# A change to a kernel

A Trainium2 kernel in raw Bass. Each change is traced through the code before it is run; then its result is given, and at the end why.

## The inputs

From the reference program:

~~~python
kernel_name = 'mk_recurrent_d2_jaxref_r8_4ec2f4'
~~~

The reference program's inputs, by name, type and shape:

~~~text
L0_attn_x: float32 [16, 512, 128]
L0_attn_w_att_val: float32 [16, 8, 8]
L0_attn_wv_w: float32 [128, 128]
L0_attn_wv_b: float32 [128]
L0_attn_out_w: float32 [128, 128]
L0_attn_out_b: float32 [128]
L0_ffn_W1: float32 [8, 128, 512]
L0_ffn_W2: float32 [8, 512, 128]
L0_ffn_Wg: float32 [128, 8]
L0_ffn_bg: float32 [8]
L1_attn_wq: float32 [128, 128]
L1_attn_wk: float32 [128, 128]
L1_attn_wv: float32 [128, 128]
L1_attn_wgq: float32 [128, 64]
L1_attn_wgk: float32 [128, 64]
L1_attn_wgv: float32 [128, 64]
L1_attn_r_out_w: float32 [64, 128]
L1_attn_gate_local_w: float32 [16, 8]
L1_attn_gate_remote_w: float32 [16, 8]
L1_attn_w_out: float32 [128, 128]
L1_ffn_wqkv: float32 [2, 128, 1536]
L1_ffn_q_scale: float32 [2, 64]
L1_ffn_k_scale: float32 [2, 64]
L1_ffn_wo: float32 [2, 512, 128]
L1_ffn_ln_g: float32 [2, 128]
L1_ffn_ln_b: float32 [2, 128]
L1_ffn_w1: float32 [2, 128, 682]
L1_ffn_b1: float32 [2, 682]
L1_ffn_w2: float32 [2, 341, 128]
L1_ffn_b2: float32 [2, 128]
~~~

## The kernel

This version passes the check below. Parts that the changes do not touch are left out, as marked.

~~~python
from contextlib import ExitStack
import numpy as np
import concourse.bass as bass
from concourse import mybir
ALU = mybir.AluOpType
ACT = mybir.ActivationFunctionType
AX = mybir.AxisListType
F32 = mybir.dt.float32
BF16 = mybir.dt.bfloat16
I32 = mybir.dt.int32
P = 128
B, T, E = 16, 512, 128
NT = T // P
H0, D0 = 16, 8
NX, HX = 8, 512
XC = HX // P
WIN = 32
LH, NL = 8, 64
POOL = T // NL
FH, FD, FW = 8, 64, 64
INNER = FH * FD
HID = int(E * 4 * 2 / 3)
HC = [(c, min(P, HID - c)) for c in range(0, HID, P)]
DEPTH = 2
UNITS = FH // 2 * NT
SPLIT = 3
STACK = SPLIT * SPLIT * D0
ROWS = STACK + 2
G = H0 // 4
LKEYS = P + WIN
FKEYS = P + FW
EPS = 1e-5
MASKED = -1e30
A_FIRST, A_MAX, A_PROJ, A_END, A_NEXT = 0, 13, 139, 173, 176
A_GROUP = (15, 37, 60, 84)
A_EXPERT = (110, 117, 124, 131, 144, 151, 158, 165)
EARLY = 4
A_KNOTS = (0, 15, 37, 60, 84, 108, 124, 140, 156, 172, 200)
PACE = (1, 10, 30, 50, 70, 88, 110, 140, 170, 200, 250)
B_AT = 9
LAYER = 110
LAYER_AT = B_AT + 79
UNIT = 1.8
QKV = 7
HEAD_SCALE = float(D0) ** -0.5
QK_SCALE = 8.0
RSQRT_MAGIC = float(0x5F3759DF)
def shape_constants():
    bf = mybir.dt.np(BF16)
    c = {"ident": np.eye(P, dtype=np.float32), "ident_bf": np.eye(P, dtype=np.float32).astype(bf)}
    c["ones_bf"] = np.ones((2, 8 * T), np.float32).astype(bf)
    q, k = np.arange(P)[:, None], np.arange(LKEYS)[None, :] - WIN
    c["win_q"] = np.where((k > q - WIN) & (k <= q), 0.0, MASKED)
# ... lines 54 to 59 left out
    t = np.arange(T).reshape(NT, P).T[:, :, None]
    lat = np.arange(NL)
    c["lat_q"] = np.where(lat[None, None, :] <= t // POOL, 0.0, MASKED).reshape(P, NT * NL)
    c["lat_k"] = np.where((np.arange(P) % NL)[:, None] <= np.arange(T)[None, :] // POOL, 0.0, MASKED)
    for n in ("win_q", "win_k", "band_q", "band_k", "lat_q", "lat_k"):
        c[n] = c[n].astype(np.float32).astype(bf)
    c["blocks"] = np.kron(np.eye(H0), np.ones((D0, 1))).astype(np.float32)
    sel = np.zeros((P, FH, P), np.float32)
    for h in range(FH):
# ... lines 69 to 76 left out
    sign = np.where(np.arange(FD) < FD // 2, -1.0, 1.0)
    rot = np.stack([np.cos(freq) * scale, np.sin(freq) * scale * sign,
                    np.cos(freq) / scale, np.sin(freq) / scale * sign])
    c["rotary"] = rot.reshape(4, NT, P, FD).transpose(2, 0, 1, 3).reshape(P, 4 * T // P * FD).astype(np.float32)
    return {n: np.ascontiguousarray(a) for n, a in c.items()}
class Banks:
    def __init__(self, tiles, filled, emptied, plan):
        self.tiles, self.filled, self.emptied = tiles, filled, emptied
        self.number, self.outs = {}, {}
        count = dict.fromkeys(emptied, 0)
        self.plan = [product for product, _ in plan]
        for n, (product, engines) in enumerate(plan):
            assert product not in self.number, product
            self.number[product] = n
            for e in engines:
                count[e] += 1
            self.outs[product] = {e: (emptied[e], count[e]) for e in engines}
    def bank(self, product):
        return self.tiles[self.number[product] % len(self.tiles)]
    def made(self, product):
        return self.filled, self.number[product] + 1
    def brought(self, product, engine):
        return self.outs[product][engine]
    def take(self, pe, product):
        n = self.number[product] - len(self.tiles)
        for semaphore, value in self.outs[self.plan[n]].values() if n >= 0 else ():
            pe.wait_ge(semaphore, value)
        return self.bank(product)
    def full(self, eng, product):
        eng.wait_ge(*self.made(product))
        return self.bank(product)
def paced(stream):
    for slot in stream:
        yield float(np.interp(slot, A_KNOTS, PACE))
def merge(*streams):
    heads = [next(s, None) for s in streams]
    while any(h is not None for h in heads):
        n = min((h, i) for i, h in enumerate(heads) if h is not None)[1]
        heads[n] = next(streams[n], None)
def mixer_kernel(nc, x_in, att_w, wv0T, wv0_b, wo0T, wo0_b, W1, W2, Wg, bg, wq, wk, wv, wgqk, wgv,
                 r_out, gate_l, gate_r, w_out, wqkv, q_sc, k_sc, wo, ln_g, ln_b, w1, b1, w2, b2,
                 consts, out):
    ctx = ExitStack()
    with ctx:
        def sb(name, shape, dt=F32):
            return ctx.enter_context(nc.sbuf_tensor(name, shape, dt))
        sems = []
        def sem(name):
            sems.append(ctx.enter_context(nc.semaphore(name)))
            return sems[-1]
        banks = [ctx.enter_context(nc.psum_tensor(f"bank{i}", [P, T], F32)) for i in range(8)]
        ident, ident_bf = sb("ident", [P, P]), sb("ident_bf", [P, P], BF16)
        win_q, win_k = sb("win_q", [P, LKEYS], BF16), sb("win_k", [P, LKEYS], BF16)
        band_q, band_k = sb("band_q", [P, FKEYS], BF16), sb("band_k", [P, FKEYS], BF16)
        lat_q, lat_k = sb("lat_q", [P, NT, NL], BF16), sb("lat_k", [P, T], BF16)
        blocks, pick = sb("blocks", [P, H0]), sb("pick", [P, FH, P], BF16)
        att_c, attW = sb("att_c", [P, D0]), sb("attW", [P, E])
        wv0_s, wo0_s = sb("wv0_s", [P, E]), sb("wo0_s", [P, E])
        bv0, bo0 = sb("bv0", [P, E]), sb("bo0", [P, E])
        Wg_s, bg_s = sb("Wg_s", [P, NX]), sb("bg_s", [P, NX])
        wq_s, wk_s, wv_s, w_out_s = (sb(n, [P, E]) for n in ("wq_s", "wk_s", "wv_s", "w_out_s"))
        wgqk_s, wgv_s, r_out_s = sb("wgqk_s", [P, E]), sb("wgv_s", [P, NL]), sb("r_out_s", [NL, E])
        gcol, gateW = sb("gcol", [P, 2]), sb("gateW", [P, 2, H0])
        wqkv_s, wo_s = sb("wqkv_s", [P, DEPTH, 3 * INNER]), sb("wo_s", [P, DEPTH, INNER // P, E])
        w1_s, w2_s = sb("w1_s", [P, DEPTH, 2 * HID]), sb("w2_s", [P, DEPTH, len(HC), E])
# ... lines 142 to 148 left out
        RING = 2
        Kst_a, Qst_a = sb("Kst_a", [ROWS, RING, 4, T], BF16), sb("Qst_a", [ROWS, RING, 4, T], BF16)
        V_a = sb("V_a", [P, NT, H0, D0 + 1])
        nmax_a, mparts_a = sb("nmax_a", [P, G, NT, 4]), sb("mparts_a", [P, G, NT, 2, 4])
        mhi_a, mT_a = sb("mhi_a", [P, G, NT, 4], BF16), sb("mT_a", [8, 2, T], BF16)
        PR_A = 8
# ... lines 155 to 166 left out
        xnT_b, hT = sb("xnT_b", [P, T]), sb("hT", [P, T])
        pool_b, psum_l = sb("pool_b", [P, 2, NL]), sb("psum_l", [P, 2, NL])
        V_b, V_l = sb("V_b", [P, NT, H0, D0 + 1]), sb("V_l", [P, 4, 32])
        nmax_b, mparts_b = sb("nmax_b", [P, G, NT, 4]), sb("mparts_b", [P, G, NT, 2, 4])
        mhi_b, mT_b = sb("mhi_b", [P, G, NT, 4], BF16), sb("mT_b", [8, 2, T], BF16)
        nmax_l, mhi_l = sb("nmax_l", [P, NT, LH]), sb("mhi_l", [P, NT, LH], BF16)
        mparts_l, mT_l = sb("mparts_l", [P, NT, 2, LH]), sb("mT_l", [2 * LH, T], BF16)
        PR_B = 4
        prob_b = sb("prob_b", [P, PR_B, T])
        res_b = prob_b[:, 0:3, :]
        og_b, rden_b = sb("og_b", [P, T]), sb("rden_b", [P, 32])
        loc_b, rem_b = sb("loc_b", [P, NT, E]), sb("rem_b", [P, NT, NL])
        gate_b = sb("gate_b", [P, NT, 2, H0])
        mix_b, s_b = sb("mix_b", [P, T]), sb("s_b", [P, T])
        kT = sb("kT", [P, FH // 2, 2, T])
        V_f = sb("V_f", [P, NT, FH, FD + 1])
        ss, rn = sb("ss", [P, 2, FH]), sb("rn", [P, 2, 3, 2 * FH])
        nmax_f, mhi_f = sb("nmax_f", [P, NT, FH]), sb("mhi_f", [P, NT, FH], BF16)
        mparts_f, mT_f = sb("mparts_f", [P, NT, 2, FH]), sb("mT_f", [P, T], BF16)
        rden_f = sb("rden_f", [P, 2, 2])
        AREA = RING * 4 * T + LH * (T + NL) // 2 + 3 * T
        area, used = sb("area", [P, AREA]), [0]
        def take_area(words, rows=P):
            used[0] += words
            assert used[0] <= AREA, used
            return area[0:rows, used[0] - words:used[0]]
        Kst_b, Qst_b = (take_area(RING * 4 * T // 2, ROWS).bitcast(BF16).rearrange("p (r h t) -> p r h t", r=RING, t=T)
                        for _ in range(2))
        Qst_l = take_area(LH * T // 2, ROWS).bitcast(BF16).rearrange("p (h t) -> p h t", t=T)
        Kst_l = take_area(LH * NL // 2, ROWS).bitcast(BF16).rearrange("p (h t) -> p h t", t=NL)
        assert 3 * SPLIT * T // 2 <= used[0]
        parts_b = area[:, 0:3 * SPLIT * T // 2].bitcast(BF16).rearrange("p (w c t) -> p w c t", w=3, t=T)
        qkg_b = take_area(3 * T).rearrange("p (w t) -> p w t", t=T)
        used[0] = 0
        qk_raw, sq = (take_area(4 * INNER).rearrange("p (b a n) -> p b a n", b=2, a=2) for _ in range(2))
        cosp = prob_b[:].rearrange("p r t -> p (r t)").rearrange("p (b a n) -> p b a n", b=2, a=2)
        qT = take_area(FH // 2 * T).rearrange("p (c t) -> p c t", t=T)
        used[0] = 0
        oT_f = take_area(INNER // P * T).rearrange("p (c t) -> p c t", t=T)
        gelu_f, u_f = take_area(T), take_area(len(HC) * T).rearrange("p (c t) -> p c t", t=T)
        otok_f = sb("otok_f", [P, 2, NT, P])
        qk_rot = otok_f[:].rearrange("p c t d -> p (c t d)").rearrange("p (a n) -> p a n", a=2)
        def scratch(name, shape):
            return nc.dram_tensor(name, shape, BF16, kind="Internal").ap()
        dq_a, dk_a, dm_a = scratch("dq_a", [SPLIT, P, SPLIT, T]), scratch("dk_a", [P, SPLIT, T]), scratch("dm_a", [G, 8, T])
        dq_b, dk_b, dm_b = scratch("dq_b", [SPLIT, P, SPLIT, T]), scratch("dk_b", [P, SPLIT, T]), scratch("dm_b", [G, 8, T])
        dq_l, dk_l, dm_l = scratch("dq_l", [SPLIT, 64, SPLIT, T]), scratch("dk_l", [64, SPLIT, NL]), scratch("dm_l", [16, T])
        acc_a, acc_b = banks[3], banks[7]
        s_weights, s_setup, s_zeroed = sem("weights"), sem("setup"), sem("zeroed")
        rotary = prob_a[:, 0:2, :].rearrange("p a t -> p (a t)").rearrange("p (a t d) -> p a t d", a=4, d=FD)
        with nc.Block() as block:
            @block.sync
            def _(sp):
                loads = [(ident[:], consts["ident"]), (ident_bf[:], consts["ident_bf"]),
                         (win_q[:], consts["win_q"]), (win_k[:], consts["win_k"]),
                         (band_q[:], consts["band_q"]), (band_k[:], consts["band_k"]),
                         (lat_q[:], consts["lat_q"].rearrange("p (t l) -> p t l", l=NL)), (lat_k[:], consts["lat_k"]),
                         (blocks[:], consts["blocks"]), (pick[:], consts["pick"].rearrange("p (h k) -> p h k", k=P)),
                         (rotary, consts["rotary"].rearrange("p (a t d) -> p a t d", a=4, d=FD)),
                         (att_c[:], att_w.rearrange("h d e -> (h d) e")), (wv0_s[:], wv0T), (wo0_s[:], wo0T),
                         (bv0[:], wv0_b.partition_broadcast(P)), (bo0[:], wo0_b.partition_broadcast(P)),
                         (Wg_s[:], Wg), (bg_s[:], bg.partition_broadcast(P)),
                         (wq_s[:], wq), (wk_s[:], wk), (wv_s[:], wv), (w_out_s[:], w_out),
                         (wgqk_s[:], wgqk), (wgv_s[:], wgv), (r_out_s[:], r_out),
                         (gcol[:, 0:1], gate_l.rearrange("h (d o) -> (h d) o", o=1)),
                         (gcol[:, 1:2], gate_r.rearrange("h (d o) -> (h d) o", o=1)),
                         (wqkv_s[:], wqkv.rearrange("l d n -> d l n")),
                         (wo_s[:], wo.rearrange("l (c p) d -> p l c d", p=P)),
                         (w1_s[:], w1.rearrange("l d n -> d l n")),
                         (Kst_a[STACK:ROWS, :, :, :].rearrange("p r h t -> p (r h t)"), consts["ones_bf"])]
                for l in range(DEPTH):
                    loads += [(dst[:, l:l + 1], src[l, :].rearrange("(d o) -> d o", o=1)) for dst, src in ((lng_s, ln_g), (lnb_s, ln_b))]
                    loads += [(b2_s[:, l, :], b2[l, :].partition_broadcast(P)),
                              (qks[:, l, 0, :], q_sc[l, :].partition_broadcast(P)),
                              (qks[:, l, 1, :], k_sc[l, :].partition_broadcast(P))]
                    for c, (c0, n) in enumerate(HC):
                        loads += [(w2_s[0:n, l, c, :], w2[l, c0:c0 + n, :])]
                        loads += [(b1_s[0:n, l, half, c:c + 1],
                                   b1[l, half * HID + c0:half * HID + c0 + n].rearrange("(p o) -> p o", o=1))
                                  for half in range(2)]
                for dst, src in loads:
                    sp.dma_start(dst, src).then_inc(s_weights, 16)
                sp.wait_ge(s_weights, 16 * len(loads))
                sp.sem_inc(s_setup, 1)
            @block.vector
            def _(dve):
# ... lines 253 to 262 left out
                dve.wait_ge(s_setup, 1)
                blk = blocks[:].unsqueeze(2).to_broadcast([P, H0, D0])
                nc.vector.tensor_tensor(attW[:].rearrange("p (h e) -> p h e", e=D0), blk,
                                        att_c[:].unsqueeze(1).to_broadcast([P, H0, D0]), ALU.mult)
                for g in range(2):
                    nc.vector.tensor_scalar(gateW[:, g, :], blocks[:], gcol[:, g:g + 1], None, ALU.mult)
# ... lines 269 to 278 left out
        def engine_sems(p):
            return {e: sem(f"{p}_emptied_by_{e}") for e in ("act", "dve")}
# ... lines 281 to 287 left out
        a_dve_step = sem("a_dve_step")
        b_x, b_xn, b_pool, b_split, b_spill = (sem(n) for n in ("b_x", "b_xn", "b_pool", "b_split", "b_spill"))
        b_ones, b_lstack = sem("b_ones"), sem("b_lstack")
        b_stack = [sem(f"b_stack{g}") for g in range(G)]
        b_mparts, b_mspill, b_mrow = sem("b_mparts"), [sem(f"b_mspill{g}") for g in range(G)], [sem(f"b_mrow{g}") for g in range(G)]
        b_lmparts, b_lmspill, b_lmrow = sem("b_lmparts"), sem("b_lmspill"), sem("b_lmrow")
        b_av, b_og, b_gate, b_mix = (sem(n) for n in ("b_av", "b_og", "b_gate", "b_mix"))
        b_filled, b_emptied = sem("b_filled"), engine_sems("b")
# ... lines 296 to 301 left out
        plan_head = [("xnT", ["act"]), ("xw", ["act"]), ("v", ["dve"]), ("logits", ["dve"])]
        plan_a = [(f, ["dve"]) for f in first[0]] + [(("mT", 0), ["act"])]
        def plan_experts(e0, e1):
            return sum(([(("hid", e, c), ["act"]) for c in range(XC)] + [(("y", e), ["dve"])] for e in range(e0, e1)), [])
        for g in range(G):
# ... lines 307 to 310 left out
            if g + 1 < G:
                plan_a.append((("mT", g + 1), ["act"]))
            plan_a.append((("oT", g), ["dve"]))
        plan_a += plan_experts(0, EARLY) + [("otokT", ["act"]), ("proj", ["dve"])] + plan_experts(EARLY, NX)
        bfirst = [[("first", g, t, h) for t in range(NT) for h in range(2)] for g in range(G)]
        bsecond = [[("second", g, k, h) for k in range(NT) for h in range(2)] for g in range(G)]
        plan_b = [("xnT", ["act"]), ("q", ["act"]), ("k", ["act"]), ("gqk", ["act", "dve"]),
                  ("v", ["act"]), ("gv", ["act"]), ("gates", ["act"])]
        plan_b += [(f, ["dve"]) for f in bfirst[0]] + [(("mT", 0), ["act"])]
        plan_b += [(("lfirst", t), ["dve"]) for t in range(NT)] + [("lmT", ["act"])]
        for g in range(G):
            for n in range(8):
                if g + 1 < G:
                    plan_b.append((bfirst[g + 1][n], ["dve"]))
                plan_b.append((bsecond[g][n], ["act"]))
            if g + 1 < G:
                plan_b.append((("mT", g + 1), ["act"]))
            plan_b.append((("oT", g), ["dve"]))
        plan_b += [(("lsecond", u), ["act"]) for u in range(4)] + [("loT", ["dve"]), ("remT", ["act"])]
# ... lines 330 to 352 left out
        BA = Banks(banks[0:3], a_filled, a_emptied, plan_a)
        BH = Banks(banks[0:3], h_filled, h_emptied, plan_head)
        BB = Banks(banks[4:7], b_filled, b_emptied, plan_b)
        def transposes(dst, src, n=E, inc=None):
            for t in range(NT):
                last = nc.tensor.transpose(dst[0:n, t * P:(t + 1) * P], src[:, t, :], ident[:])
            last.then_inc(inc, 1)
        def chain(eng, s):
            count = [0]
            def link(ins):
                count[0] += 1
                ins.then_inc(s, 1)
                eng.wait_ge(s, count[0])
            return link
        def rsqrt(link, v, y, t):
            link(nc.vector.tensor_scalar(y.bitcast(I32), v.bitcast(I32), 1, None, ALU.logical_shift_right))
            link(nc.vector.tensor_scalar(y.bitcast(I32), y.bitcast(I32), -1.0, RSQRT_MAGIC, ALU.mult, ALU.add))
            for _ in range(3):
                link(nc.vector.scalar_tensor_tensor(out=t, in0=v, scalar=-0.5, in1=y, op0=ALU.mult, op1=ALU.mult))
                link(nc.vector.tensor_tensor(t, t, y, ALU.mult))
                link(nc.vector.scalar_tensor_tensor(out=y, in0=t, scalar=1.5, in1=y, op0=ALU.add, op1=ALU.mult))
        def layernorm(link, src, dst, stats, mv, rs, inc):
            for t in range(NT):
                last = nc.vector.bn_stats(stats[:, t, :], src[:, t, :])
            link(last)
            for t in range(NT):
                last = nc.vector.bn_aggr(mv[:, t, :], stats[:, t, :])
            link(last)
            link(nc.vector.tensor_scalar(rs[:, 0, :], mv[:, :, 1], EPS, None, ALU.add))
            rsqrt(link, rs[:, 0, :], rs[:, 1, :], rs[:, 2, :])
            for t in range(NT):
                last = nc.vector.tensor_scalar(dst[:, t, :], src[:, t, :], mv[:, t, 0:1], rs[:, 1, t:t + 1],
                                               ALU.subtract, ALU.mult)
            last.then_inc(inc, 1)
        def split(link, src, res, parts, inc):
            link(nc.vector.tensor_copy(parts[0], src))
            link(nc.vector.tensor_tensor(res, src, parts[0], ALU.subtract))
            link(nc.vector.tensor_copy(parts[1], res))
            link(nc.vector.tensor_tensor(res, res, parts[1], ALU.subtract))
            nc.vector.tensor_copy(parts[2], res).then_inc(inc, 1)
        def split_max(link, nmax, mhi, parts, inc):
            link(nc.vector.tensor_copy(mhi, nmax))
            nc.vector.tensor_copy(parts[0], mhi)
            nc.vector.tensor_tensor(parts[1], nmax, mhi, ALU.subtract).then_inc(inc, 1)
        def spill(sp, parts_q, parts_k, dq, dk, s):
            for i in range(SPLIT):
                sp.dma_start(dq[i, :, 0:SPLIT - i, :], parts_q[:, i:SPLIT, :]).then_inc(s, 16)
                if i:
                    sp.dma_start(dq[i, :, SPLIT - i:SPLIT, :], parts_q[:, 0:i, :]).then_inc(s, 16)
            sp.dma_start(dk, parts_k).then_inc(s, 16)
        SPILLED, STACKED = 6 * 16, 6 * 16
        def load_stack(sp, dq, dk, h, n, Qst, Kst, s):
            for i in range(SPLIT):
                r = slice(i * SPLIT * D0, (i + 1) * SPLIT * D0)
                rows = slice(h * D0, (h + n) * D0)
                sp.dma_start(Qst[r, :, :], dq[i, rows].rearrange("(h d) c t -> (d c) h t", d=D0)).then_inc(s, 16)
                sp.dma_start(Kst[r, :, :], dk[rows].rearrange("(h d) c t -> (d c) h t", d=D0)).then_inc(s, 16)
        def max_to_stack(sp, mT, dm, Qst, spilled, landed):
            sp.dma_start(dm, mT).then_inc(spilled, 16)
            sp.wait_ge(spilled, 16)
            sp.dma_start(Qst[STACK:ROWS, :, :], dm.rearrange("(a h) t -> a h t", a=2)).then_inc(landed, 16)
        def a_stack_load(sp, g):
            load_stack(sp, dq_a, dk_a, 4 * g, 4, Qst_a[:, g % RING], Kst_a[:, g % RING], a_stack[g])
        def head_sync(sp, b, after_body):
            yield A_NEXT
            if after_body:
                sp.wait_ge(a_x1, 1)
            sp.dma_start(x_a[:], x_in[b, :, :].rearrange("o (n p) f -> p (o n) f", p=P)).then_inc(a_x_in, 16)
            yield A_NEXT + 12
            sp.wait_ge(a_split, 1)
            spill(sp, parts_a[:, 1], parts_a[:, 0], dq_a, dk_a, a_spill)
            sp.wait_ge(a_spill, SPILLED)
            for g in range(RING):
                a_stack_load(sp, g)
            for g in range(RING):
                sp.wait_ge(a_stack[g], STACKED)
        def a_sync(sp):
            def experts(e0, e1):
                for e in range(e0, e1):
                    yield A_EXPERT[e] - 9
                    if e >= 2:
                        sp.wait_ge(*BA.made(("y", e - 2)))
                    sp.dma_start(W1_s[:, e % 2, :], W1[e]).then_inc(a_w[e % 2], 16)
                    sp.dma_start(W2_s[:, e % 2], W2[e].rearrange("(c p) d -> p c d", p=P)).then_inc(a_w[e % 2], 16)
            for g in range(G):
                yield A_GROUP[g] - 1
                sp.wait_ge(*BA.brought(("mT", g), "act"))
                max_to_stack(sp, mT_a[:, g % 2, :], dm_a[g], Qst_a[:, g % RING], a_mspill[g], a_mrow[g])
                if g + RING < G:
                    yield A_GROUP[g] + 19
                    sp.wait_ge(*BA.made(second[g][-1]))
                    a_stack_load(sp, g + RING)
            yield from experts(0, NX)
        def head_tensor(pe, after_body):
            yield A_NEXT + 2
            pe.wait_ge(a_xn, 1)
# ... lines 449 to 462 left out
        def a_tensor(pe):
            def first_pass(g, n):
                _, _, j, t = f = first[g][n]
                if n == 0 and g >= RING:
                    pe.wait_ge(a_stack[g], STACKED)
                nc.tensor.matmul(BA.take(pe, f)[:], Qst_a[0:STACK, g % RING, j, t * P:(t + 1) * P],
                                 Kst_a[0:STACK, g % RING, j, :], start=True, stop=True).then_inc(a_filled, 1)
            def max_rows(g):
                pe.wait_ge(a_mparts, g + 1)
                transposes(BA.take(pe, ("mT", g)), mparts_a[:, g].rearrange("p t a j -> p t (a j)"), 8, a_filled)
            def values(g, k):
                pe.wait_ge(*BA.brought(("second", g, k, 3), "act"))
                if k == 0:
                    if g:
                        pe.wait_ge(a_og, g)
                for j in range(4):
                    last = nc.tensor.matmul(acc_a[32 * j:32 * j + D0 + 1, :], V_a[:, k, 4 * g + j, :],
                                            prob_a[:, (4 * k + j) % PR_A, :], start=(k == 0), stop=(k == NT - 1))
                last.then_inc(a_av, 1)
# ... lines 482 to 502 left out
            for g in range(G):
                for n in range(16):
# ... lines 505 to 509 left out
                    _, _, k, j = s = second[g][n]
                    nc.tensor.matmul(BA.take(pe, s)[:], Kst_a[:, g % RING, j, k * P:(k + 1) * P], Qst_a[:, g % RING, j, :],
                                     start=True, stop=True).then_inc(a_filled, 1)
                    if n % 4 == 1 and n > 4:
# ... lines 514 to 532 left out
        def head_scalar(act):
            yield A_NEXT + 3
            for n, product in enumerate(("xnT", "xw")):
                nc.scalar.activation(kq_a[:, n, :], BH.full(act, product)[:], ACT.Copy).then_inc(h_emptied["act"], 1)
                if n == 0:
                    yield A_NEXT + 5
        def a_scalar(act):
            def bring(product, dst, func=ACT.Copy, rows=P, **kw):
                nc.scalar.activation(dst, BA.full(act, product)[0:rows, :], func, **kw).then_inc(a_emptied["act"], 1)
            def experts(e0, e1):
                for e in range(e0, e1):
                    for c in range(XC):
                        yield A_EXPERT[e] + c
                        if c == 0:
                            if e:
                                act.wait_ge(*BA.made(("y", e - 1)))
                            else:
                                act.wait_ge(a_av, 4 * G)
                        bring(("hid", e, c), hid_a[:, c, :], ACT.Gelu_apprx_tanh)
            yield A_MAX + 1
            bring(("mT", 0), mT_a[:, 0, :], rows=8)
            for g in range(G):
                for n in range(16):
# ... lines 556 to 560 left out
                if g + 1 < G:
                    if g >= 1:
                        act.wait_ge(a_mspill[g - 1], 16)
                    bring(("mT", g + 1), mT_a[:, (g + 1) % 2, :], rows=8)
                act.wait_ge(a_av, 4 * g + 4)
                if g:
                    act.wait_ge(*BA.made(("oT", g - 1)))
                nc.scalar.activation(og_a[:], acc_a[:], ACT.Copy).then_inc(a_og, 1)
            yield from experts(0, EARLY)
# ... lines 570 to 572 left out
            yield A_END
            act.wait_ge(*BA.made("proj"))
            act.wait_ge(*BA.brought(("y", NX - 1), "dve"))
            nc.scalar.activation(th_a[:], y_a[:], ACT.Tanh, scale=0.5).then_inc(a_tanh, 1)
        def head_vector(dve, link):
# ... lines 578 to 583 left out
            nc.vector.tensor_tensor(V_a[:, :, :, 0:D0], ps[:].rearrange("p (t h d) -> p t h d", t=NT, d=D0),
                                    bv0[:].rearrange("p (h d) -> p h d", d=D0).unsqueeze(1)
                                    .to_broadcast([P, NT, H0, D0]), ALU.add).then_inc(emptied, 1)
            ps = BH.full(dve, "logits")
            nc.vector.tensor_tensor(lg_a[:], ps[:, 0:NT * NX].rearrange("p (t e) -> p t e", e=NX),
# ... lines 589 to 598 left out
            dve.wait_ge(*BH.brought("xw", "act"))
            split(link, kq_a[:], res_a, [parts_a[:, :, c, :] for c in range(SPLIT)], a_split)
        def a_vector(dve, link, beside_b):
            emptied = a_emptied["dve"]
            def first_pass(g, n):
                _, _, j, t = f = first[g][n]
                nc.vector.tensor_reduce(out=nmax_a[:, g, t, j:j + 1], in_=BA.full(dve, f)[:], op=ALU.max, axis=AX.X,
                                        negate=True).then_inc(emptied, 1)
            def max_parts(g):
                dve.wait_ge(*BA.brought(first[g][-1], "dve"))
                split_max(link, nmax_a[:, g], mhi_a[:, g], [mparts_a[:, g, :, p, :] for p in range(2)], a_mparts)
# ... lines 610 to 618 left out
                            last = nc.vector.tensor_scalar(y, src, hot, None, ALU.mult)
                        else:
                            last = nc.vector.scalar_tensor_tensor(out=y, in0=src, scalar=hot, in1=y, op0=ALU.mult, op1=ALU.add)
                    last.then_inc(emptied, 1)
            for n in range(16):
                yield A_FIRST + 0.7 * n
                first_pass(0, n)
            yield A_MAX - 1
            max_parts(0)
            for g in range(G):
                for n in range(16):
                    yield A_GROUP[g] + 1.2 * n
                    if g + 1 < G:
                        first_pass(g + 1, n)
                yield A_GROUP[g] + 19.5
                if g + 1 < G:
                    max_parts(g + 1)
                yield A_GROUP[g] + 21
                ps = BA.full(dve, ("oT", g))[:].rearrange("p (t j c) -> p t j c", t=NT, c=32)
                link(nc.vector.reciprocal(rden_a[:], ps[:, :, :, D0]))
                nc.vector.tensor_tensor(otok_a[:, :, 32 * g:32 * g + 32].rearrange("p t (j d) -> p t j d", d=D0),
                                        ps[:, :, :, 0:D0], rden_a[:].unsqueeze(3).to_broadcast([P, NT, 4, D0]),
                                        ALU.mult).then_inc(emptied, 1)
            yield from experts(0, EARLY)
            yield A_PROJ + 3
            tiles = "p (t e) -> p t e"
            ps = BA.full(dve, "proj")
            nc.vector.tensor_tensor(s_a[:].rearrange(tiles, e=E), ps[:].rearrange(tiles, e=E),
                                    bo0[:].unsqueeze(1).to_broadcast([P, NT, E]), ALU.add).then_inc(emptied, 1)
            yield from experts(EARLY, NX)
            yield A_END + 1
            dve.wait_ge(a_tanh, 1)
            link(nc.vector.scalar_tensor_tensor(out=th_a[:], in0=th_a[:], scalar=1.0, in1=y_a[:], op0=ALU.add, op1=ALU.mult))
            link(nc.vector.tensor_tensor(th_a[:], th_a[:], s_a[:], ALU.mult))
            if beside_b:
                dve.wait_ge(b_x, 1)
            nc.vector.scalar_tensor_tensor(out=x1_a[:].rearrange("p t e -> p (t e)"), in0=th_a[:], scalar=0.5,
                                           in1=x_a[:].rearrange("p t e -> p (t e)"), op0=ALU.mult, op1=ALU.add).then_inc(a_x1, 1)
        def b_sync(sp, b):
            yield 4
            sp.wait_ge(b_split, 1)
            spill(sp, parts_b[:, 0], parts_b[:, 1], dq_b, dk_b, b_spill)
            spill(sp, parts_b[0:64, 2], parts_b[64:P, 2, :, 0:NL], dq_l, dk_l, b_spill)
            sp.wait_ge(b_spill, 2 * SPILLED)
            sp.dma_start(Kst_b[STACK:ROWS].rearrange("p r h t -> p (r h t)"), consts["ones_bf"]).then_inc(b_ones, 16)
            sp.dma_start(Kst_l[STACK:ROWS].rearrange("p h t -> p (h t)"), consts["ones_bf"][:, 0:LH * NL]).then_inc(b_ones, 16)
            def stack(g):
                load_stack(sp, dq_b, dk_b, 4 * g, 4, Qst_b[:, g % RING], Kst_b[:, g % RING], b_stack[g])
            stack(0)
            load_stack(sp, dq_l, dk_l, 0, LH, Qst_l, Kst_l, b_lstack)
            stack(1)
            yield B_AT + 11
            sp.wait_ge(*BB.brought(("mT", 0), "act"))
            max_to_stack(sp, mT_b[:, 0, :], dm_b[0], Qst_b[:, 0], b_mspill[0], b_mrow[0])
            sp.wait_ge(*BB.brought("lmT", "act"))
            max_to_stack(sp, mT_l[:], dm_l, Qst_l, b_lmspill, b_lmrow)
            for g in range(G):
                if g + 1 < G:
                    yield B_AT + 23 + 12 * g
                    sp.wait_ge(*BB.made(bsecond[g][-1]))
                    if g + RING < G:
                        stack(g + RING)
                    sp.wait_ge(*BB.brought(("mT", g + 1), "act"))
                    max_to_stack(sp, mT_b[:, (g + 1) % 2, :], dm_b[g + 1], Qst_b[:, (g + 1) % RING], b_mspill[g + 1], b_mrow[g + 1])
            yield LAYER_AT + LAYER * DEPTH + 4
            sp.wait_ge(b_out, 1)
            sp.dma_start(out[b, :, :].rearrange("o (n p) f -> p (o n) f", p=P), x_f[:]).then_inc(b_stored, 16)
            sp.wait_ge(b_stored, 16)
        def b_gpsimd(pool):
            yield 0
            nc.gpsimd.tensor_copy(x_b[:], x1_a[:]).then_inc(b_x, 1)
            for l in range(DEPTH):
                for t in range(NT):
                    yield LAYER_AT + LAYER * l + QKV * max(t - 1, 0) + t % 2 + 0.5
                    n = NT * l + t
                    pool.wait_ge(*BB.brought(("fk", l, t), "act"))
                    pool.wait_ge(f_sq, n + 1)
                    raw = qk_raw[:, t % 2].rearrange("p a (h d) -> p a h d", d=FD)
                    sin = sq[:, t % 2].rearrange("p a (h d) -> p a h d", d=FD)
                    for a in range(2):
                        for lo in (0, FD // 2):
                            hi = FD // 2 - lo
                            last = nc.gpsimd.tensor_tensor(
                                sin[:, a, :, lo:lo + 32], raw[:, a, :, hi:hi + 32],
                                rotf[:, l, 2 * a + 1, t, lo:lo + 32].unsqueeze(1).to_broadcast([P, FH, 32]), ALU.mult)
                    last.then_inc(b_pool_step, 1)
                    pool.wait_ge(b_pool_step, n + 1)
                    pool.wait_ge(f_cos, n + 1)
                    nc.gpsimd.tensor_tensor(cosp[:, t % 2], cosp[:, t % 2], sq[:, t % 2], ALU.add).then_inc(f_turned, 1)
        def b_tensor(pe):
            yield 1
            pe.wait_ge(b_xn, 1)
            transposes(BB.take(pe, "xnT"), xn_b, inc=b_filled)
            yield 2
            pe.wait_ge(*BB.brought("xnT", "act"))
            for product, w in (("q", wq_s), ("k", wk_s), ("gqk", wgqk_s)):
                nc.tensor.matmul(BB.take(pe, product)[:], w[:], xnT_b[:], start=True, stop=True).then_inc(b_filled, 1)
            yield 3
            ps = BB.take(pe, "v")
            for t in range(NT):
                last = nc.tensor.matmul(ps[:, t * E:(t + 1) * E], xnT_b[:, t * P:(t + 1) * P], wv_s[:], start=True, stop=True)
            last.then_inc(b_filled, 1)
            pe.wait_ge(b_pool, 1)
            nc.tensor.matmul(BB.take(pe, "gv")[:, 0:NL], pool_b[:].rearrange("p a l -> p (a l)"), wgv_s[:],
                             start=True, stop=True).then_inc(b_filled, 1)
            pe.wait_ge(*BB.brought("q", "act"))
            ps = BB.take(pe, "gates")
            for t in range(NT):
                last = nc.tensor.matmul(ps[:, t * 32:(t + 1) * 32], qkg_b[:, 0, t * P:(t + 1) * P],
                                        gateW[:].rearrange("p g h -> p (g h)"), start=True, stop=True)
            last.then_inc(b_filled, 1)
            def first_pass(g, n):
                _, _, t, hp = f = bfirst[g][n]
                if n == 0:
                    pe.wait_ge(b_stack[g], STACKED)
                skip = WIN if t == 0 else 0
                nk = LKEYS - skip
# ... lines 736 to 739 left out
                for a in range(2):
                    last = nc.tensor.matmul(ps[:, a * nk:(a + 1) * nk], Qst_b[0:STACK, g % RING, 2 * hp + a, t * P:(t + 1) * P],
                                            Kst_b[0:STACK, g % RING, 2 * hp + a, k0:k0 + nk], start=False, stop=(a == 1))
                last.then_inc(b_filled, 1)
            def max_rows(g):
                pe.wait_ge(b_mparts, g + 1)
                transposes(BB.take(pe, ("mT", g)), mparts_b[:, g].rearrange("p t a j -> p t (a j)"), 8, b_filled)
            def values(g, k):
                pe.wait_ge(*BB.brought(("second", g, k, 1), "act"))
# ... lines 749 to 764 left out
            for t in range(NT):
                yield B_AT + 9 + t / 4
                if t == 0:
                    pe.wait_ge(b_lstack, STACKED)
                ps = BB.take(pe, ("lfirst", t))
                nc.tensor.matmul(ps[:], ident_bf[:], lat_q[:, t, :].unsqueeze(1).to_broadcast([P, LH, NL]), start=True, stop=False)
                for h in range(LH):
                    last = nc.tensor.matmul(ps[:, h * NL:(h + 1) * NL], Qst_l[0:STACK, h, t * P:(t + 1) * P],
                                            Kst_l[0:STACK, h, :], start=False, stop=(h == LH - 1))
                last.then_inc(b_filled, 1)
            yield B_AT + 10
            pe.wait_ge(b_lmparts, 1)
            transposes(BB.take(pe, "lmT"), mparts_l[:].rearrange("p t a h -> p t (a h)"), 2 * LH, b_filled)
            for g in range(G):
                for n in range(8):
# ... lines 780 to 782 left out
                    if n == 0:
                        pe.wait_ge(b_mrow[g], 16)
                        pe.wait_ge(b_ones, 32)
                    _, _, k, hp = s = bsecond[g][n]
                    nq = min(LKEYS, T - k * P)
                    ps = BB.take(pe, s)
                    nc.tensor.matmul(ps[:, 0:2 * nq], ident_bf[:], win_k[:, 0:nq].unsqueeze(1).to_broadcast([P, 2, nq]),
                                     start=True, stop=False)
                    for a in range(2):
                        last = nc.tensor.matmul(ps[:, a * nq:(a + 1) * nq], Kst_b[:, g % RING, 2 * hp + a, k * P:(k + 1) * P],
                                                Qst_b[:, g % RING, 2 * hp + a, k * P:k * P + nq], start=False, stop=(a == 1))
                    last.then_inc(b_filled, 1)
                    if n % 2 == 0 and n:
# ... lines 796 to 803 left out
            for u in range(4):
                yield B_AT + 63 + u
                if u == 0:
                    pe.wait_ge(b_lmrow, 16)
                ps = BB.take(pe, ("lsecond", u))
                nc.tensor.matmul(ps[:], ident_bf[:], lat_k[:], start=True, stop=False, skip_group_check=True)
                for a in range(2):
                    last = nc.tensor.matmul(ps[64 * a:64 * a + 64, :], Kst_l[:, 2 * u + a, :], Qst_l[:, 2 * u + a, :],
                                            start=False, stop=(a == 1), skip_group_check=True)
                last.then_inc(b_filled, 1)
# ... lines 814 to 824 left out
            pe.wait_ge(*BB.brought("loT", "dve"))
            transposes(BB.take(pe, "remT"), rem_b, NL, b_filled)
            yield B_AT + 70
            pe.wait_ge(*BB.brought("remT", "act"))
            ps = BB.take(pe, "rproj")
            for t in range(NT):
                last = nc.tensor.matmul(ps[:, t * E:(t + 1) * E], og_b[0:NL, t * P:(t + 1) * P], r_out_s[:], start=True, stop=True)
            last.then_inc(b_filled, 1)
            yield B_AT + 71
# ... lines 834 to 841 left out
            for l in range(DEPTH):
                s0 = LAYER_AT + LAYER * l
                def queries_keys_T(t):
                    pe.wait_ge(f_rot, NT * l + t + 1)
                    for a in range(2):
                        ps = BB.take(pe, ("qkT", l, t, a))
                        for c in range(FH // 2):
                            last = nc.tensor.transpose(ps[:, c * P:(c + 1) * P], qk_rot[:, a, c * P:(c + 1) * P], ident[:])
                        last.then_inc(b_filled, 1)
# ... lines 851 to 881 left out
                def keys_first(n):
# ... lines 883 to 885 left out
                    nq = min(FKEYS, T - k * P)
                    q = slice(k * P, k * P + nq)
                    ps = BB.take(pe, ("fsecond", l, n))
                    nc.tensor.matmul(ps[:, 0:2 * nq], ident_bf[:], band_k[:, 0:nq].unsqueeze(1).to_broadcast([P, 2, nq]),
# ... lines 890 to 954 left out
        def b_scalar(act):
            def bring(product, dst, func=ACT.Copy, rows=slice(0, P), cols=slice(0, T), last=True, **kw):
                ins = nc.scalar.activation(dst, BB.full(act, product)[rows, cols], func, **kw)
                if last:
                    ins.then_inc(b_emptied["act"], 1)
            def shifted(product):
                bring(product, hT[0:64, :], rows=slice(0, 64), last=False)
                bring(product, hT[64:P, 1:T], rows=slice(64, P), cols=slice(0, T - 1))
# ... lines 963 to 986 left out
            for g in range(G):
                for n in range(8):
# ... lines 989 to 992 left out
                    if g == 0 and n == 0:
                        act.wait_ge(b_split, 1)
                    bring(bsecond[g][n], prob_b[:, n % PR_B, 0:2 * nq], ACT.Exp, cols=slice(0, 2 * nq), scale=HEAD_SCALE)
                yield B_AT + 21 + 12 * g
                if g + 1 < G:
                    if g >= 1:
                        act.wait_ge(b_mspill[g - 1], 16)
                    bring(("mT", g + 1), mT_b[:, (g + 1) % 2, :], rows=slice(0, 8))
                act.wait_ge(b_av, 4 * g + 4)
                if g:
                    act.wait_ge(*BB.made(("oT", g - 1)))
                nc.scalar.activation(og_b[:], acc_b[:], ACT.Copy).then_inc(b_og, 1)
            for u in range(4):
# ... lines 1006 to 1008 left out
            act.wait_ge(b_av, 4 * G + 1)
            act.wait_ge(*BB.made(("oT", G - 1)))
            nc.scalar.activation(og_b[:], acc_b[:], ACT.Copy).then_inc(b_og, 1)
            yield B_AT + 69
            bring("remT", og_b[0:NL, :], rows=slice(0, NL))
            yield B_AT + 71
            act.wait_ge(*BB.made("rproj"))
            bring("mixT", og_b[:])
            yield B_AT + 72
            bring("wout", s_b[:])
            for l in range(DEPTH):
                s0 = LAYER_AT + LAYER * l
                def queries_keys_T(t):
                    ps = BB.full(act, ("qkT", l, t, 0))
                    nc.scalar.activation(qT[:, :, t * P:(t + 1) * P], ps[:].rearrange("p (c q) -> p c q", q=P), ACT.Copy)\
                        .then_inc(b_emptied["act"], 1)
                    ps = BB.full(act, ("qkT", l, t, 1))
                    for a in range(2):
                        half = slice(64 * a, 64 * a + 64)
                        last = nc.scalar.activation(kT[half, :, a, t * P:(t + 1) * P],
                                                    ps[half, :].rearrange("p (c q) -> p c q", q=P), ACT.Copy)
                    last.then_inc(b_emptied["act"], 1)
# ... lines 1031 to 1049 left out
                for n in range(UNITS + 2):
                    yield s0 + 54 + UNIT * n
                    if n < UNITS:
                        nq = min(FKEYS, T - n % NT * P)
                        if n >= NT:
                            act.wait_ge(*BB.made(("fav", l, n - NT + (n % NT < NT - 1))))
                        bring(("fsecond", l, n), prob_b[:, n % PR_B, 0:2 * nq], ACT.Exp, cols=slice(0, 2 * nq), scale=QK_SCALE)
                    if n % NT == 1 and n > NT:
# ... lines 1058 to 1072 left out
        def b_vector(dve):
# ... lines 1074 to 1098 left out
            def first_pass(g, n):
                _, _, t, hp = f = bfirst[g][n]
                nk = LKEYS - (WIN if t == 0 else 0)
                nc.vector.tensor_reduce(out=nmax_b[:, g, t, 2 * hp:2 * hp + 2],
                                        in_=BB.full(dve, f)[:, 0:2 * nk].rearrange("p (a k) -> p a k", a=2),
                                        op=ALU.max, axis=AX.X, negate=True).then_inc(emptied, 1)
            def max_parts(g):
                dve.wait_ge(*BB.brought(bfirst[g][-1], "dve"))
                split_max(link, nmax_b[:, g], mhi_b[:, g], [mparts_b[:, g, :, p, :] for p in range(2)], b_mparts)
# ... lines 1108 to 1138 left out
            nc.vector.tensor_tensor(rem_b[:].rearrange("p t (h d) -> p (t h) d", d=D0), ps[:, :, 0:D0],
                                    rden_b[:].unsqueeze(2).to_broadcast([P, NT * LH, D0]), ALU.mult).then_inc(emptied, 1)
            yield B_AT + 70
            dve.wait_ge(b_gate, 1)
            heads = "p t (h d) -> p t h d"
            def gate(g):
                return gate_b[:, :, g, :].unsqueeze(3).to_broadcast([P, NT, H0, D0])
# ... lines 1146 to 1153 left out
            for l in range(DEPTH):
                s0 = LAYER_AT + LAYER * l
                def normalised(t):
                    n = NT * l + t
                    if n:
                        dve.wait_ge(*BB.made(("qkT", (n - 1) // NT, (n - 1) % NT, 1)))
                    dve.wait_ge(f_turned, n + 1)
                    nc.vector.tensor_tensor(qk_rot.rearrange("p a (h d) -> p (a h) d", d=FD),
                                            cosp[:, t % 2].rearrange("p a (h d) -> p (a h) d", d=FD),
                                            rn[:, t % 2, 1, :].unsqueeze(2).to_broadcast([P, 2 * FH, FD]), ALU.mult).then_inc(f_rot, 1)
                    dve.wait_ge(f_rot, n + 1)
# ... lines 1165 to 1194 left out
                for n in range(UNITS):
# ... lines 1196 to 1198 left out
                    if c >= 2 and k == 0:
                        dve.wait_ge(*BB.made(("foT", l, c - 2)))
                    link(nc.vector.reciprocal(rden_f[:, n % 2], ps[:, :, FD]))
                    nc.vector.tensor_tensor(otok_f[:, c % 2, k, :].rearrange("p (a d) -> p a d", a=2), ps[:, :, 0:FD],
# ... lines 1203 to 1237 left out
        def clear_all():
            nc.multi_engine_barrier(list(nc.engines), sems_to_clear=range(lo, hi + 1))
        def iteration(body, row_next, row_b):
            def streams(a, head, b):
                return merge(*([paced(a)] if body else []), *([paced(head)] if row_next is not None else []), *([b] if row_b is not None else []))
            with nc.Block() as block:
                @block.sync
                def _(sp):
                    streams(a_sync(sp), head_sync(sp, row_next, body), b_sync(sp, row_b))
                @block.gpsimd
                def _(pool):
                    if row_b is not None:
                        merge(b_gpsimd(pool))
                @block.tensor
                def _(pe):
                    streams(a_tensor(pe), head_tensor(pe, body), b_tensor(pe))
                @block.scalar
                def _(act):
                    streams(a_scalar(act), head_scalar(act), b_scalar(act))
                @block.vector
                def _(dve):
                    link = chain(dve, a_dve_step)
                    streams(a_vector(dve, link, row_b is not None), head_vector(dve, link), b_vector(dve))
# ... lines 1261 to 1268 left out
_SAME = {"att_w": "L0_attn_w_att_val", "wv0_b": "L0_attn_wv_b", "wo0_b": "L0_attn_out_b", "W1": "L0_ffn_W1",
# ... lines 1270 to 1274 left out
def kernel(**inputs):
# ... lines 1276 to 1281 left out
    consts = shape_constants()
    nc = bacc.Bacc("TRN2", target_bir_lowering=False, num_devices=1)
    arrays = {}
    def dram(name, array):
        arrays[name] = np.ascontiguousarray(array)
        return nc.dram_tensor(name, array.shape, mybir.dt.from_np(array.dtype), kind="ExternalInput").ap()
    aps = {n: dram(f"in_{n}", v) for n, v in laid.items()}
    const_aps = {n: dram(f"const_{n}", v) for n, v in consts.items()}
    out = nc.dram_tensor("out_0", (B, T, E), F32, kind="ExternalOutput").ap()
# ... lines 1291 to 1294 left out
~~~

## The check

Each version is built for the chip and then run in the instruction-level simulator with its race detector on. The run must end, and the outputs must be finite and agree with the reference within bounds. A version can fail by a data race, a semaphore race, a deadlock, NaN or inf, wrong values, a read of memory that it has not written, or a refusal by the build. The simulator fills memory that was never written with NaN and refuses most reads of bytes that still belong to an earlier tile.

## Change 1, to the kernel above

~~~diff
--- before.py
+++ after.py
@@ -655,31 +655,6 @@
             nc.vector.scalar_tensor_tensor(out=x1_a[:].rearrange("p t e -> p (t e)"), in0=th_a[:], scalar=0.5,
                                            in1=x_a[:].rearrange("p t e -> p (t e)"), op0=ALU.mult, op1=ALU.add).then_inc(a_x1, 1)
         def b_sync(sp, b):
-            yield 4
-            sp.wait_ge(b_split, 1)
-            spill(sp, parts_b[:, 0], parts_b[:, 1], dq_b, dk_b, b_spill)
-            spill(sp, parts_b[0:64, 2], parts_b[64:P, 2, :, 0:NL], dq_l, dk_l, b_spill)
-            sp.wait_ge(b_spill, 2 * SPILLED)
-            sp.dma_start(Kst_b[STACK:ROWS].rearrange("p r h t -> p (r h t)"), consts["ones_bf"]).then_inc(b_ones, 16)
-            sp.dma_start(Kst_l[STACK:ROWS].rearrange("p h t -> p (h t)"), consts["ones_bf"][:, 0:LH * NL]).then_inc(b_ones, 16)
-            def stack(g):
-                load_stack(sp, dq_b, dk_b, 4 * g, 4, Qst_b[:, g % RING], Kst_b[:, g % RING], b_stack[g])
-            stack(0)
-            load_stack(sp, dq_l, dk_l, 0, LH, Qst_l, Kst_l, b_lstack)
-            stack(1)
-            yield B_AT + 11
-            sp.wait_ge(*BB.brought(("mT", 0), "act"))
-            max_to_stack(sp, mT_b[:, 0, :], dm_b[0], Qst_b[:, 0], b_mspill[0], b_mrow[0])
-            sp.wait_ge(*BB.brought("lmT", "act"))
-            max_to_stack(sp, mT_l[:], dm_l, Qst_l, b_lmspill, b_lmrow)
-            for g in range(G):
-                if g + 1 < G:
-                    yield B_AT + 23 + 12 * g
-                    sp.wait_ge(*BB.made(bsecond[g][-1]))
-                    if g + RING < G:
-                        stack(g + RING)
-                    sp.wait_ge(*BB.brought(("mT", g + 1), "act"))
-                    max_to_stack(sp, mT_b[:, (g + 1) % 2, :], dm_b[g + 1], Qst_b[:, (g + 1) % RING], b_mspill[g + 1], b_mrow[g + 1])
             yield LAYER_AT + LAYER * DEPTH + 4
             sp.wait_ge(b_out, 1)
             sp.dma_start(out[b, :, :].rearrange("o (n p) f -> p (o n) f", p=P), x_f[:]).then_inc(b_stored, 16)
@@ -687,6 +662,31 @@
         def b_gpsimd(pool):
             yield 0
             nc.gpsimd.tensor_copy(x_b[:], x1_a[:]).then_inc(b_x, 1)
+            yield 4
+            pool.wait_ge(b_split, 1)
+            spill(pool, parts_b[:, 0], parts_b[:, 1], dq_b, dk_b, b_spill)
+            spill(pool, parts_b[0:64, 2], parts_b[64:P, 2, :, 0:NL], dq_l, dk_l, b_spill)
+            pool.wait_ge(b_spill, 2 * SPILLED)
+            pool.dma_start(Kst_b[STACK:ROWS].rearrange("p r h t -> p (r h t)"), consts["ones_bf"]).then_inc(b_ones, 16)
+            pool.dma_start(Kst_l[STACK:ROWS].rearrange("p h t -> p (h t)"), consts["ones_bf"][:, 0:LH * NL]).then_inc(b_ones, 16)
+            def stack(g):
+                load_stack(pool, dq_b, dk_b, 4 * g, 4, Qst_b[:, g % RING], Kst_b[:, g % RING], b_stack[g])
+            stack(0)
+            load_stack(pool, dq_l, dk_l, 0, LH, Qst_l, Kst_l, b_lstack)
+            stack(1)
+            yield B_AT + 11
+            pool.wait_ge(*BB.brought(("mT", 0), "act"))
+            max_to_stack(pool, mT_b[:, 0, :], dm_b[0], Qst_b[:, 0], b_mspill[0], b_mrow[0])
+            pool.wait_ge(*BB.brought("lmT", "act"))
+            max_to_stack(pool, mT_l[:], dm_l, Qst_l, b_lmspill, b_lmrow)
+            for g in range(G):
+                if g + 1 < G:
+                    yield B_AT + 23 + 12 * g
+                    pool.wait_ge(*BB.made(bsecond[g][-1]))
+                    if g + RING < G:
+                        stack(g + RING)
+                    pool.wait_ge(*BB.brought(("mT", g + 1), "act"))
+                    max_to_stack(pool, mT_b[:, (g + 1) % 2, :], dm_b[g + 1], Qst_b[:, (g + 1) % RING], b_mspill[g + 1], b_mrow[g + 1])
             for l in range(DEPTH):
                 for t in range(NT):
                     yield LAYER_AT + LAYER * l + QKV * max(t - 1, 0) + t % 2 + 0.5
~~~

### Trace

1. Hunk by hunk.
 - Hunk 1, `b_sync`: the whole front of the generator goes. It held the wait on `b_split`, two `spill` calls, the ones rows of `Kst_b`/`Kst_l`, `stack(0)`, the latent `load_stack`, `stack(1)`, and the max-row loop. The output store stays.
 - Hunk 2, `b_gpsimd`: the same text goes in with `pool` for `sp`, after the `x_b` copy and before the layer loop. Buffers: `parts_b`, `Qst_b`, `Kst_b`, `Qst_l`, `Kst_l`, `mT_b`, `mT_l`, and DRAM `dq_b`, `dk_b`, `dm_b`, `dq_l`, `dk_l`, `dm_l`. Semaphores: `b_spill`, `b_ones`, `b_stack[g]`, `b_lstack`, `b_mspill[g]`, `b_mrow[g]`, `b_lmspill`, `b_lmrow`. No shape or index changes.

2. Is every moved transfer legal on the GpSimd queue? The Trainium skill's DMA page restricts the plain DMA transpose to SP/ACT, while cast and accumulate belong to GpSimd. `load_stack` uses `.rearrange("(h d) c t -> (d c) h t", d=D0)`, an access-pattern view on the DRAM side with no transpose flag. Strides: d is `SPLIT*T` = 1536 elements and c is T = 512, so (d c) is one dim of 24 with step 512; h steps 8*1536; t has step 1. The SBUF side is `Qst[r, :, :]`, 24 partitions in dim 0, then 4 x 512 in the row. The dtypes are bf16 on both sides: `scratch` makes BF16, `parts_b` and the stacks are bitcast to BF16, `mT_b`/`mT_l` are declared BF16, and `ones_bf` is bf16. No transfer touches PSUM. The operands are legal.

3. Element counts. `Kst_b[STACK:ROWS]` is 2 partitions (72 and 73) of RING*4*T = 2*4*512 = 4096 elements, and `ones_bf` is (2, 8*512) = (2, 4096). `Kst_l[STACK:ROWS]` is 2 x 8*64 = 512 against `[:, 0:LH * NL]` = 512. `dm.rearrange("(a h) t -> a h t", a=2)`: for `dm_b[g]` (8, 512) this gives (2, 4, 512), matching `Qst_b[72:74, slot]`; for `dm_l` (16, 512) it gives (2, 8, 512), matching `Qst_l`. These agree.

4. Could the software descriptor rings overflow? The main spill's rows are T bf16 = 1 KiB. Main spill, counted as single 512-element rows: four groups of 384 rows over 16 engines, about 24 each, so near 96 per engine; the latent spill is about half of that. Then comes a full wait, `pool.wait_ge(b_spill, 2 * SPILLED)`. In flight afterwards: each `stack` is 6 transfers of 24*4 = 96 runs, and the latent load is 6 transfers of 24*8 = 192. With k = 12 dividing 24, that is 48 + 96 + 48 = 192 runs per engine, plus completions and a few ones rows. The skill gives a 16 KiB per partition carveout and 16 B descriptors, with rings over 16 partitions, so room is on the order of a thousand per engine. That is well clear, and no SBUF allocation grows.

5. Semaphore totals. Each `spill` makes 3 + 2 + 1 = 6 transfers, 96 increments. Two calls make 192, equal to 2*SPILLED. A wait for the full sum cannot be met early, since no other transfer uses `b_spill`. Each `b_stack[g]` gets 6*16 = 96 = STACKED, waited by `pe.wait_ge(b_stack[g], STACKED)`. `b_ones` reaches 32, waited in full by the tensor engine. `b_mspill[g]`, `b_mrow[g]`, `b_lmspill` and `b_lmrow` each take one 16. Does SP still increment any of them? `a_sync` and `head_sync` use `a_*` names only, and the trimmed `b_sync` increments only `b_stored`. Each semaphore still has one issuing queue.

6. Completion against issue order. In the area, `parts_b` overlaps `Kst_b`/`Qst_b`, so loads over it must follow the end of the spill reads and of the DRAM writes. Queue order would not give that; the full `b_spill` wait does, and it precedes the ones rows and `stack(0)`. In `max_to_stack`, `sp.wait_ge(spilled, 16)` runs on the passed engine, now Pool, between `dm` write and read. Does the ones write collide with `stack`? Rows 72 to 73 against rows 0 to 71: disjoint.

7. Ring reuse. g=0: slot 0 is refilled by `stack(2)` after `BB.made(bsecond[0][-1])`, when all second-pass matmuls on slot 0 are complete, the first pass being earlier on the tensor queue. Then `mT` 1 goes to slot 1. g=1: `stack(3)` fills slot 1 after `bsecond[1][-1]`; `mT` 2 goes to slot 0. g=2: no stack, `mT` 3 goes to slot 1. g=3: nothing. For `mT_b`, the scalar engine waits `b_mspill[g - 1]` before rewriting a half. All of these gates moved with their transfers or remain on their consumers.

8. Deadlock on Pool? Its stream is alone: `merge(b_gpsimd(pool))`, so the order is the text order. The `x_b` copy with `b_x` stays first; `a_vector` needs `b_x` before writing `x1_a`, and the path to `b_split` starts from that copy. Next are waits on `b_split`, spills, `mT` 0, `lmT`, then per group. Could the tensor, scalar or vector engine need a later Pool increment to supply one of these? The later ones are `b_pool_step` and `f_turned`, consumed in layer code from LAYER_AT = 88, while the last moved yield is 9 + 23 + 24 = 56. The first layer wait, on `("fk", l, t)`, belongs after the mixer. Parts of the tensor and scalar streams are left out, but the moved waits keep their relative order and nothing Pool issued formerly lay among them.

9. What did SP lose? Its a-side and head transfers no longer sit behind b waits, so they may issue earlier. `head_sync` still has `sp.wait_ge(a_x1, 1)` before overwriting `x_a`, and `a_split` before its spill. Expert weights wait `BA.made(("y", e - 2))`; group loads wait `BA.made(second[g][-1])`. `x1_a`'s writer waits `b_x` on its own. `Qst_a` reloading for the next row follows `a_x1`, which follows all group matmuls through `proj` and `y`. No a-side hazard rested on a b wait.

10. Neighbours on Pool. The layer's `tensor_tensor` writes `sq`, which overlaps the stacks' area. Pool may issue it only after `BB.brought(("fk", l, t), "act")` and `f_sq`; these follow tensor work that waited on all stack and max-row loads, as before. Between iterations, `clear_all` barriers all engines, and every moved DMA semaphore has a consumer waiting for its full count. The lines closing `iteration` are partly left out. Generators: `b_sync` still yields, so `merge` accepts it. `stack`, `g` and `BB` resolve in scope.

11. Weighing. The DVE port lock can delay software descriptors, which costs time only. The riskiest new access is Pool's `stack(0)` over bytes that `parts_b` just held, closed by `pool.wait_ge(b_spill, 2 * SPILLED)`. A builder limit on the software queue is the residual doubt. The forecast is a pass.

Verdict before the run: it passes the check (chance of passing: 90 in 100).

### Result

The version failed with a semaphore race.

~~~text
SemaphoreRace: Pool (I-5638) drains, which waits for semaphore $137 b_spill to reach 384, the software DGE's count for the DMAs it queued on it, but the semaphore is at 192 after being decremented or cleared without a dma_reset: on hardware Pool is still waiting (dma_reset the semaphore before clearing it).
~~~

## Trying a fix

The message says that Pool, at drain I-5638, waits for `b_spill` ($137) to reach 384, while the semaphore stands at 192. One iteration queues two `spill` calls of 6 transfers: 2 * 6 * 16 = 192. The software DGE keeps its own running count, so a second iteration brings it to 384. `clear_all` clears `lo` to `hi` between iterations but leaves that count alone, so the semaphore restarts at 0 and ends at 192. Changing `spill(sp, ...)` to `spill(pool, ...)` set this off. The other moved transfers, on `b_ones`, `b_stack`, `b_lstack`, `b_mspill`, `b_mrow`, `b_lmspill` and `b_lmrow`, have the same slip. Pool has to reset the DGE's counts before each clear. `clear_all` is the one place that covers all these semaphores and keeps the move.

~~~diff
--- before.py
+++ after.py
@@ -1237,4 +1237,5 @@
         lo, hi = min(s.num for s in sems), max(s.num for s in sems)
         def clear_all():
+            nc.gpsimd.dma_reset(range(lo, hi + 1))
             nc.multi_engine_barrier(list(nc.engines), sems_to_clear=range(lo, hi + 1))
         def iteration(body, row_next, row_b):
~~~

The reset precedes the barrier's clear in Pool's order, so each iteration's software count starts again at 0 and `b_spill` meets 192. The layer work at the end of `b_gpsimd` likely follows every full wait on the moved transfers, so none should be in flight. The range also holds semaphores of other engines; if the block's end does not order them, the reset may race. The argument form of `dma_reset` is the other risk. A pass is more likely than not. Chance of passing: 72 in 100.

The patched version passed the check.

The pass confirms that `nc.gpsimd.dma_reset(range(lo, hi + 1))` ahead of the clear cures the fault; the patched version was not run on a chip. All moved transfers stay on Pool. The range also takes in semaphores that Pool's DMAs do not use, and no run tested a narrower one. The cause says `clear_all` clears "between iterations"; its call lies in left-out lines, so that was a guess, which the pass supports.

## Why change 1 failed

The rule comes from the message. The software DGE keeps a count per semaphore for the DMAs that Pool queued on it, and the Pool drain in the message waits for that count, so a clear of the semaphore that comes before such a drain, as here, needs a `dma_reset` first. A satisfied `wait_ge` does not reset the count.

Before the change these DMAs were issued from `sp`, which is HWDGE. Pool's software DGE had queued nothing on the cleared semaphores, and the same clear was harmless.

The message says that on hardware Pool is still waiting, so a chip would hang; that harm rests on the message alone.

The trace in hindsight. Step 10 went wrong: "Between iterations, `clear_all` barriers all engines, and every moved DMA semaphore has a consumer waiting for its full count." That treats a clear after a satisfied wait as harmless whichever engine issued the DMAs. The drain's own target was never asked about.

Step 5 counted one row's increments correctly, but stopped there. The printed `sems_to_clear=range(lo, hi + 1)` had no `dma_reset` beside it, and in the printed Pool body the change is the first to queue software-DGE DMAs. With the drain rule known, those lines were enough to raise the question; the patched version adds the missing reset at that line.

Step 11 therefore named the wrong riskiest place: the reuse of the `parts_b` bytes is indeed closed by the full wait.

To carry over. When Pool queues DMAs through the software DGE on a semaphore that is later cleared, as when DMAs move there from the sync queue, carry the software DGE's count past the clear to the next Pool drain and look for a `dma_reset` before the clear. A decrement of such a semaphore raises the same question, for the message names it beside the clear.
